# A change to a kernel

A Trainium2 kernel in Tile for eight cores. Each change is traced through the code before it is run; then its result is given, and at the end why.

## The inputs

From the reference program:

~~~python
kernel_name = 'mk_prb_d1_jaxref_r4_728603'
~~~

The reference program's inputs, by name, type and shape, before any split over the cores:

~~~text
L0_attn_x: bfloat16 [16, 1024, 256]
L0_attn_log_A: bfloat16 [256, 32]
L0_attn_B_w: bfloat16 [32, 256]
L0_attn_B_b: bfloat16 [32]
L0_attn_C_w: bfloat16 [32, 256]
L0_attn_C_b: bfloat16 [32]
L0_attn_D_skip: bfloat16 [256]
L0_attn_dt_w: bfloat16 [256, 256]
L0_attn_dt_b: bfloat16 [256]
L0_ffn_wg: bfloat16 [256, 8]
L0_ffn_w1: bfloat16 [8, 256, 1024]
L0_ffn_b1: bfloat16 [8, 1024]
L0_ffn_w2: bfloat16 [8, 1024, 256]
L0_ffn_b2: bfloat16 [8, 256]
~~~

## The kernel

This version passes the check below.

~~~python
import numpy as np
import concourse.bass as bass
import concourse.tile as tile
from concourse import mybir
from concourse.kernels.custom_comms.mesh import tile_mesh_allgather_device
BF = mybir.dt.bfloat16
F32 = mybir.dt.float32
I32 = mybir.dt.int32
U32 = mybir.dt.uint32
ACTF = mybir.ActivationFunctionType
OP = mybir.AluOpType
AX = mybir.AxisListType
NCORE = 8
S = 1024
D = 256
NST = 32
E = 8
H = 1024
NT = 16
CAP = 4096
NSLOT_T = 39
NG = 4
GN = NST // NG
def input_shard_spec():
    return {"L0_attn_x": (("core_a", "core_b", "hbm"), None, None)}
def kernel(tc: tile.TileContext, ins: dict, outs: list) -> None:
    nc = tc.nc
    x = ins["L0_attn_x"]
    out = outs[0]
    groups = [list(range(NCORE))]
    sel_d = nc.inline_tensor(
        np.kron(np.eye(4, dtype=np.float32), np.ones((1, 128), np.float32)), name="c_sel"
    )
    iota8_d = nc.inline_tensor(np.arange(8, dtype=np.float32)[None, :], name="c_iota8")
    iotaj_d = nc.inline_tensor(
        np.repeat(np.arange(40, dtype=np.float32), 8)[None, :], name="c_iotaj"
    )
    before_d = nc.inline_tensor(np.tril(np.ones((8, 8), np.float32), -1), name="c_before")
    from contextlib import ExitStack
    with ExitStack() as stk:
        cst = stk.enter_context(tc.tile_pool(name="cst", bufs=1))
        big = stk.enter_context(tc.tile_pool(name="big", bufs=1))
        tmp = stk.enter_context(tc.tile_pool(name="tmp", bufs=2))
        rep = stk.enter_context(tc.tile_pool(name="rep", bufs=GN + 2))
        lop = stk.enter_context(tc.tile_pool(name="lop", bufs=3))
        ysp = stk.enter_context(tc.tile_pool(name="ysp", bufs=2 * NG + 1))
        ffp = stk.enter_context(tc.tile_pool(name="ffp", bufs=2))
        dr = stk.enter_context(tc.tile_pool(name="dr", bufs=1, space=bass.MemoryType.DRAM))
        psU = stk.enter_context(tc.psum_pool(name="psU", bufs=2))
        psY = stk.enter_context(tc.psum_pool(name="psY", bufs=1))
        psM = stk.enter_context(tc.psum_pool(name="psM", bufs=2))
        def mtile(shape, dt=F32):
            return psM.tile(shape, dt, name="m", tag="m")
        nc.scalar.preload_act_table_set("natural_log_exp_and_others")
        x_sb = big.tile([128, NT, D], BF, name="x_sb", tag="x_sb")
        def load_x(eng, s, q):
            lo = s * 8 + q * 4
            eng.dma_start(
                out=x_sb[:, lo : lo + 4, :],
                in_=x[s, q * 512 : (q + 1) * 512, :].rearrange("(i p) d -> p i d", p=128),
            )
        load_x(nc.sync, 0, 0)
        dtw = tmp.tile([128, 2, D], BF, name="dtw", bufs=1)
        nc.scalar.dma_start(out=dtw[:], in_=ins["L0_attn_dt_w"][:, :].rearrange("(k p) d -> p k d", p=128))
        load_x(nc.scalar, 0, 1)
        bcw = tmp.tile([64, D], BF, name="bcw", bufs=1)
        nc.scalar.dma_start(out=bcw[0:32, :], in_=ins["L0_attn_B_w"][:, :])
        nc.scalar.dma_start(out=bcw[32:64, :], in_=ins["L0_attn_C_w"][:, :])
        dtb = cst.tile([128, 2], BF, name="dtb")
        nc.sync.dma_start(out=dtb[:], in_=ins["L0_attn_dt_b"][:].rearrange("(k p) -> p k", p=128))
        logA = tmp.tile([128, 2, NST], BF, name="logA", bufs=1)
        nc.sync.dma_start(out=logA[:], in_=ins["L0_attn_log_A"][:, :].rearrange("(k p) n -> p k n", p=128))
        bb = cst.tile([128, NST], BF, name="bb")
        nc.sync.dma_start(
            out=bb[:],
            in_=ins["L0_attn_B_b"][:].rearrange("(o n) -> o n", o=1).partition_broadcast(128).rearrange("p o n -> p (o n)"),
        )
        cb = cst.tile([32, 1], BF, name="cb")
        nc.sync.dma_start(out=cb[:], in_=ins["L0_attn_C_b"][:].rearrange("(p o) -> p o", o=1))
        load_x(nc.sync, 1, 0)
        load_x(nc.sync, 1, 1)
        wg = cst.tile([128, 2, E], BF, name="wg")
        nc.sync.dma_start(out=wg[:], in_=ins["L0_ffn_wg"][:, :].rearrange("(k p) e -> p k e", p=128))
        dsk = cst.tile([128, 2], BF, name="dsk")
        nc.sync.dma_start(out=dsk[:], in_=ins["L0_attn_D_skip"][:].rearrange("(k p) -> p k", p=128))
        iota8 = cst.tile([128, 8], F32, name="iota8")
        nc.sync.dma_start(out=iota8[:], in_=iota8_d[0:1, :].partition_broadcast(128).rearrange("p o e -> p (o e)"))
        iotaj = cst.tile([1, 40, 8], BF, name="iotaj")
        nc.gpsimd.memset(iotaj[:], 0.0)
        pid = nc.sync.partition_id()
        before = cst.tile([128, 8], F32, name="before")
        nc.sync.dma_start(
            out=before[:],
            in_=before_d[bass.ds(pid, 1), :].partition_broadcast(128).rearrange("p o e -> p (o e)"),
        )
        ones = cst.tile([128, 128], BF, name="ones")
        nc.gpsimd.memset(ones[:], 1.0)
        ident = cst.tile([128, 128], BF, name="ident")
        nc.gpsimd.affine_select(
            out=ident[:], in_=ones[:], pattern=[[1, 128]], compare_op=OP.is_equal, fill=0.0, base=0, channel_multiplier=-1
        )
        upper = cst.tile([128, 128], BF, name="upper")
        nc.gpsimd.affine_select(
            out=upper[:], in_=ones[:], pattern=[[1, 128]], compare_op=OP.is_gt, fill=0.0, base=0, channel_multiplier=-1
        )
        sel = cst.tile([128, 512], BF, name="sel")
        nc.gpsimd.memset(sel[:], 0.0)
        nc.gpsimd.dma_start(out=sel[0:4, :], in_=sel_d[:, :])
        nc.gpsimd.dma_start(out=iotaj[:], in_=iotaj_d[0:1, :].rearrange("o (j e) -> o j e", e=8))
        negA = cst.tile([128, 2, NST], F32, name="negA")
        dtb_f = cst.tile([128, 2], F32, name="dtb_f")
        nc.gpsimd.tensor_copy(dtb_f[:], dtb[:])
        cb_f = cst.tile([32, 1], F32, name="cb_f")
        dsk_f = cst.tile([128, 2], F32, name="dsk_f")
        diagD = cst.tile([128, 2, 128], BF, name="diagD")
        def late_consts():
            nc.gpsimd.tensor_copy(cb_f[:], cb[:])
            nc.gpsimd.tensor_scalar(negA[:], negA[:], -1.0, None, OP.mult)
            nc.gpsimd.tensor_copy(dsk_f[:], dsk[:])
            for k in range(2):
                nc.gpsimd.tensor_scalar(diagD[:, k, :], ident[:], dsk_f[:, k : k + 1], None, OP.mult)
        eps = cst.tile([128, 1], F32, name="eps")
        nc.vector.memset(eps[:], 1e-5)
        wT = cst.tile([128, 2, D], BF, name="wT")
        bcT = cst.tile([128, 2, 64], BF, name="bcT")
        pt = mtile([128, 2, D], BF)
        for k in range(2):
            for m in range(2):
                nc.tensor.transpose(pt[:, k, m * 128 : (m + 1) * 128], dtw[:, m, k * 128 : (k + 1) * 128], ident[:])
        nc.scalar.copy(wT[:], pt[:])
        pt = mtile([128, 2, 64], BF)
        for k in range(2):
            nc.tensor.transpose(pt[:, k, :], bcw[:, k * 128 : (k + 1) * 128], ident[0:64, 0:64])
        nc.scalar.copy(bcT[:], pt[:])
        mv = cst.tile([128, NT, 2], F32, name="mv")
        rstd = cst.tile([128, NT], F32, name="rstd")
        xn = big.tile([128, NT, D], BF, name="xn", tag="xn")
        xnT = big.tile([128, 2, NT * 128], BF, name="xnT")
        def stats(lo, hi):
            sts = []
            for i in range(lo, hi):
                st = tmp.tile([128, nc.vector.BN_STATS_DIM], F32, name="bnst", bufs=8)
                nc.vector.bn_stats(st[:], x_sb[:, i, :])
                sts.append(st)
            for i in range(lo, hi):
                nc.vector.bn_aggr(mv[:, i, :], sts[i - lo][:])
            lv = tmp.tile([128, 8], F32, name="lv")
            nc.scalar.activation(lv[:, 0 : hi - lo], mv[:, lo:hi, 1], ACTF.Ln, bias=eps[:])
            nc.scalar.activation(rstd[:, lo:hi], lv[:, 0 : hi - lo], ACTF.Exp, scale=-0.5)
        def normalise(lo, hi):
            for i in range(lo, hi):
                nc.vector.tensor_scalar(
                    xn[:, i, :], x_sb[:, i, :], mv[:, i, 0:1], rstd[:, i : i + 1], OP.subtract, OP.mult
                )
        def flip(dst, src, lo):
            p = mtile([128, 2, 512], BF)
            for k in range(2):
                for j in range(4):
                    nc.tensor.transpose(
                        p[:, k, j * 128 : (j + 1) * 128], src[:, lo + j, k * 128 : (k + 1) * 128], ident[:]
                    )
            nc.scalar.copy(dst[:, :, lo * 128 : (lo + 4) * 128], p[:])
        todo = {}
        def at(i, fn, *args):
            todo.setdefault(i, []).append((fn, args))
        dt = big.tile([128, 2, NT * 128], F32, name="dt")
        wTok = big.tile([128, NT, D], BF, name="wTok")
        b_sb = big.tile([128, NT, NST], BF, name="b_sb")
        c_dram = [dr.tile([NST, S], BF, name="c_dram%d" % s) for s in range(2)]
        pbs = {}
        def proj_b(s, nb):
            pb = pbs[s, nb] = mtile([128, 4, NST])
            lo = s * 8 + nb * 4
            for j in range(4):
                for k in range(2):
                    nc.tensor.matmul(
                        pb[:, j, :],
                        lhsT=xnT[:, k, (lo + j) * 128 : (lo + j + 1) * 128],
                        rhs=bcT[:, k, 0:32],
                        start=k == 0,
                        stop=k == 1,
                    )
        def bias_b(s, nb):
            lo = s * 8 + nb * 4
            nc.vector.tensor_tensor(
                b_sb[:, lo : lo + 4, :], pbs.pop((s, nb))[:], bb[:].unsqueeze(1).to_broadcast([128, 4, NST]), OP.add
            )
        def proj_c(s, nb):
            pc = mtile([32, 512])
            for k in range(2):
                nc.tensor.matmul(
                    pc[:],
                    lhsT=bcT[:, k, 32:64],
                    rhs=xnT[:, k, s * 1024 + nb * 512 : s * 1024 + (nb + 1) * 512],
                    start=k == 0,
                    stop=k == 1,
                )
            c_sb = tmp.tile([32, 512], BF, name="c_sb", tag="w")
            if s == 0:
                nc.vector.tensor_scalar(c_sb[:], pc[:], cb_f[:, 0:1], None, OP.add)
            else:
                nc.scalar.activation(c_sb[:], pc[:], ACTF.Identity, bias=cb_f[:, 0:1])
            nc.sync.dma_start(out=c_dram[s][:, nb * 512 : (nb + 1) * 512], in_=c_sb[:])
        def dt_z(s, hf, nb):
            cols = slice(s * 1024 + nb * 512, s * 1024 + (nb + 1) * 512)
            z = mtile([128, 512])
            for k in range(2):
                nc.tensor.matmul(
                    z[:], lhsT=wT[:, k, hf * 128 : (hf + 1) * 128], rhs=xnT[:, k, cols], start=k == 0, stop=k == 1
                )
            a = tmp.tile([128, 512], F32, name="sp_a")
            nc.scalar.activation(a[:], z[:], ACTF.Abs, bias=dtb_f[:, hf : hf + 1])
            return a, z
        def dt_e(hf, a, z):
            r = tmp.tile([128, 512], F32, name="sp_r")
            nc.vector.tensor_scalar(r[:], z[:], dtb_f[:, hf : hf + 1], 0.0, OP.add, OP.max)
            nc.scalar.activation(a[:], a[:], ACTF.Exp, scale=-1.0)
            nc.scalar.activation(a[:], a[:], ACTF.Ln, bias=1.0)
            return a, r
        def dt_w(s, hf, nb, eng, a, r):
            cols = slice(s * 1024 + nb * 512, s * 1024 + (nb + 1) * 512)
            eng.tensor_tensor(dt[:, hf, cols], r[:], a[:], OP.add)
            w = tmp.tile([128, 512], BF, name="w", tag="w")
            eng.tensor_tensor(w[:], dt[:, hf, cols], xnT[:, hf, cols], OP.mult)
            return w
        ZW = {}
        def dt_steps(t, s, hf, nb):
            k = (s, hf, nb)
            V = nc.vector
            def z():
                ZW[k] = dt_z(s, hf, nb)
            def e():
                ZW[k] = dt_e(hf, *ZW[k])
            def w():
                ZW[k] = dt_w(s, hf, nb, V, *ZW[k])
                cost["D"] += 1.9
            at(t, z)
            at(t + 1, e)
            at(t + 3, w)
            at(t + 4, lambda: proj_w(s, hf, nb, ZW.pop(k)))
        def proj_w(s, hf, nb, w):
            p = mtile([128, 4, 128], BF)
            for j in range(4):
                nc.tensor.transpose(p[:, j, :], w[:, j * 128 : (j + 1) * 128], ident[:])
            lo = s * 8 + nb * 4
            nc.scalar.copy(wTok[:, lo : lo + 4, hf * 128 : (hf + 1) * 128], p[:])
        y_parts = {}
        reps = {}
        cost = {"P": 0.0, "D": 0.0}
        def rep_load(s, n):
            nc.sync.dma_start(
                out=reps[s, n][0][:],
                in_=c_dram[s][n : n + 1, :].partition_broadcast(128).rearrange("p o t -> p (o t)"),
            )
        def rep_tiles(s, n, load=True):
            cr = rep.tile([128, 1024], BF, name="cr")
            dg = rep.tile([128, 8, 128], BF, name="dg")
            nc.gpsimd.affine_select(
                out=dg[:],
                in_=b_sb[:, s * 8 : (s + 1) * 8, n : n + 1].to_broadcast([128, 8, 128]),
                pattern=[[0, 8], [1, 128]],
                compare_op=OP.is_equal,
                fill=0.0,
                base=0,
                channel_multiplier=-1,
            )
            cost["P"] += 1.05
            reps[s, n] = cr, dg
            if load:
                rep_load(s, n)
        CUTS = ((0, 512), (512, 896), (896, 1024))
        units = [
            (s, g, hf, g * GN + q, 0, 1024)
            for s in range(2) for g in range(NG) for hf in range(2) for q in range(GN)
        ][: -2 * GN]
        NW = len(units)
        ends = []
        for lo, hi in CUTS:
            units += [(1, NG - 1, hf, (NG - 1) * GN + q, lo, hi) for hf in range(2) for q in range(GN)]
            ends.append(len(units) - 1)
        NU = len(units)
        carry = cst.tile([128, 2 * GN], BF, name="carry")
        def place(i):
            w = units[i][5] - units[i][4]
            per = 1024 // w
            k = 0 if i < NW else (i - NW) % per
            return i - k, per, k * w
        firsts = [i for i in range(NU) if place(i)[0] == i]
        a_at, u_at = {}, {}
        for k, f in enumerate(firsts):
            if k >= 3:
                a_at.setdefault(firsts[k - 3], []).append(f)
            if k >= 2:
                u_at.setdefault(firsts[k - 1] - 1, []).append(f)
        def shared(store, pool, i, dt_, name, bufs):
            f, per, off = place(i)
            if i == f:
                store["buf", name, f] = pool.tile([128, 1024], dt_, name=name, tag=name, bufs=bufs)
            w = units[i][5] - units[i][4]
            return store["buf", name, f][:, off : off + w]
        bufs_ = {}
        keep = {}
        def emit_k(i):
            if i in keep:
                nc.scalar.copy(*keep.pop(i))
        y_last = {}
        ab, uu, hh, hcs, ys_ps = {}, {}, {}, {}, {}
        def emit_a(i):
            if place(i)[0] != i:
                return
            for k in range(i, i + place(i)[1]):
                s, g, hf, n, lo, hi = units[k]
                t = shared(bufs_, lop, k, F32, "abar", 4)
                nc.scalar.activation(
                    t, dt[:, hf, s * 1024 + lo : s * 1024 + hi], ACTF.Exp, scale=negA[:, hf, n : n + 1]
                )
                ab[k] = t
        def emit_u(i):
            if place(i)[0] != i:
                return
            for k in range(i, i + place(i)[1]):
                s, g, hf, n, lo, hi = units[k]
                u = shared(bufs_, psU, k, F32, "u", 2)
                dg = reps[s, n][1]
                for j in range(lo // 128, hi // 128):
                    nc.tensor.matmul(
                        u[:, j * 128 - lo : (j + 1) * 128 - lo],
                        lhsT=wTok[:, s * 8 + j, hf * 128 : (hf + 1) * 128],
                        rhs=dg[:, j, :],
                        start=True,
                        stop=True,
                    )
                uu[k] = u
        def emit_s(i):
            s, g, hf, n, lo, hi = units[i]
            w = hi - lo
            h = shared(bufs_, lop, i, BF, "h", 4)
            c = hf * GN + n % GN
            nc.vector.tensor_tensor_scan(
                h, ab.pop(i), uu.pop(i), 0.0 if lo == 0 else carry[:, c : c + 1], OP.mult, OP.add
            )
            if hi < 1024:
                keep[i] = carry[:, c : c + 1], h[:, w - 1 : w]
            hh[i] = h
            cost["D"] += 0.06 + 2.133 * w / 1024
        def emit_h(i, eng):
            s, g, hf, n, lo, hi = units[i]
            hc = shared(bufs_, lop, i, BF, "hc", 4)
            eng.tensor_tensor(hc, hh.pop(i), reps[s, n][0][:, lo:hi], OP.mult)
            hcs[i] = hc
        def emit_n(i):
            s, g, hf, n, lo, hi = units[i]
            q = n - g * GN
            w = hi - lo
            blocks = [(b, min(b + 512, w)) for b in range(0, w, 512)]
            if q == 0:
                ys_ps[0] = [psY.tile([128, 512], F32, name="y%d" % nb) for nb in range(len(blocks))]
            hc = hcs.pop(i)
            for nb, (b0, b1) in enumerate(blocks):
                nc.tensor.matmul(
                    ys_ps[0][nb][:, 0 : b1 - b0], lhsT=ident[:], rhs=hc[:, b0:b1],
                    start=q == 0, stop=q == GN - 1,
                )
            if q == GN - 1:
                ys = ysp.tile([128, 1024], BF, name="ys")
                for nb, (b0, b1) in enumerate(blocks):
                    nc.scalar.copy(ys[:, b0:b1], ys_ps[0][nb][:, 0 : b1 - b0])
                if w == 1024:
                    y_parts[s, hf, g] = ys
                else:
                    for j in range(lo // 128, hi // 128):
                        y_last[hf, j] = ys[:, j * 128 - lo : (j + 1) * 128 - lo]
        gate = cst.tile([128, NT, 2], F32, name="gate")
        slot = cst.tile([128, NT, 2], I32, name="slot")
        te = cst.tile([1, 40], I32, name="te")
        xd = dr.tile([40 * 128, D], BF, name="xd")
        od = dr.tile([40 * 128, D], BF, name="od")
        R = {}
        sh = [128, NT, E]
        sh4 = [128, NT, 2, E]
        def r_tile(name, shape, dt_=F32, tag=None):
            R[name] = tmp.tile(shape, dt_, name="r_" + name, tag=tag or "r_" + name, bufs=1)
            return R[name]
        def router_0():
            zero = ffp.tile([128, 1024], BF, name="zero", tag="hT", bufs=3)
            nc.gpsimd.memset(zero[:], 0.0)
            nc.sync.dma_start(
                out=xd[:, :].rearrange("(a p b) d -> p a (b d)", p=128, b=4),
                in_=zero[:].unsqueeze(1).to_broadcast([128, 10, 1024]),
            )
            R["xT"] = big.tile([128, 2, NT * 128], BF, name="xT", tag="xT")
        def router_1():
            xT = R["xT"]
            pl = mtile([128, NT + 1, E])
            for j in range(NT):
                for k in range(2):
                    nc.tensor.matmul(
                        pl[:, j, :], lhsT=xT[:, k, j * 128 : (j + 1) * 128], rhs=wg[:, k, :], start=k == 0, stop=k == 1
                    )
            for k in range(2):
                nc.tensor.matmul(pl[:, NT, :], lhsT=ones[:], rhs=wg[:, k, :], start=k == 0, stop=k == 1)
            R["pl"] = pl
        def router_1b():
            pl = R["pl"]
            cs = r_tile("cs", [128, E])
            nc.vector.tensor_copy(cs[:], pl[:, NT, :])
            lg = r_tile("lg", sh)
            t1 = r_tile("t1", sh)
            nc.vector.tensor_tensor(
                t1[:], mv[:, :, 0:1].to_broadcast(sh), cs[:].unsqueeze(1).to_broadcast(sh), OP.mult
            )
            nc.vector.tensor_tensor(lg[:], pl[:, 0:NT, :], t1[:], OP.subtract)
            nc.vector.tensor_tensor(lg[:], lg[:], rstd[:].unsqueeze(2).to_broadcast(sh), OP.mult)
            r_tile("mx", [128, NT, 8])
            r_tile("ix", [128, NT, 8], U32)
            cost["D"] += 0.9
        def router_2(lo):
            for j in range(lo, lo + 8):
                nc.vector.max(R["mx"][:, j, :], R["lg"][:, j, :])
            for j in range(lo, lo + 8):
                nc.vector.max_index(R["ix"][:, j, :], R["mx"][:, j, :], R["lg"][:, j, :])
            cost["D"] += 1.25
        def router_3():
            mx, ix = R["mx"], R["ix"]
            ed = r_tile("ed", [128, NT])
            nc.vector.tensor_tensor(ed[:], mx[:, :, 1], mx[:, :, 0], OP.subtract)
            nc.scalar.activation(ed[:], ed[:], ACTF.Exp)
            ixf = r_tile("ixf", [128, NT, 2])
            nc.vector.tensor_copy(ixf[:], ix[:, :, 0:2])
            mask = r_tile("mask", sh4, BF)
            for k in range(2):
                nc.vector.tensor_tensor(
                    mask[:, :, k, :], iota8[:].unsqueeze(1).to_broadcast(sh),
                    ixf[:, :, k : k + 1].to_broadcast(sh), OP.is_equal,
                )
            pp = mtile([128, 2, NT, 2 * E])
            R["pp"] = pp
            mflat = mask[:].rearrange("p i k e -> p (i k e)")
            nc.tensor.matmul(pp[:, 0, :, :].rearrange("p i c -> p (i c)"), lhsT=upper[:], rhs=mflat, start=True, stop=True)
            nc.tensor.matmul(pp[:, 1, :, :].rearrange("p i c -> p (i c)"), lhsT=ones[:], rhs=mflat, start=True, stop=True)
            tot = r_tile("tot", [128, NT, 2 * E])
            pre = r_tile("pre", sh4)
            nc.scalar.copy(tot[:], pp[:, 1, :, :])
            nc.scalar.copy(pre[:].rearrange("p i k e -> p i (k e)"), pp[:, 0, :, :])
            cost["D"] += 1.0
        def router_4():
            tot, pre, ed = R["tot"], R["pre"], R["ed"]
            den = r_tile("den", [128, NT])
            nc.vector.tensor_scalar(den[:], ed[:], 1.0, None, OP.add)
            nc.vector.reciprocal(den[:], den[:])
            cum = tot
            for lv, stp in enumerate((1, 2, 4, 8)):
                nx = tmp.tile([128, NT, 2 * E], F32, name="cum%d" % (lv % 2), tag="cum%d" % (lv % 2), bufs=1)
                nc.vector.tensor_copy(nx[:, 0:stp, :], cum[:, 0:stp, :])
                nc.vector.tensor_tensor(nx[:, stp:, :], cum[:, stp:, :], cum[:, : NT - stp, :], OP.add)
                cum = nx
            grand = r_tile("grand", [128, 2, E])
            nc.vector.tensor_copy(grand[:], cum[:, NT - 1, :].rearrange("p (k e) -> p k e", k=2))
            pref = pre[:].rearrange("p i k e -> p i (k e)")
            nc.vector.tensor_tensor(pref, pref, cum[:], OP.add)
            nc.vector.tensor_tensor(pref, pref, tot[:], OP.subtract)
            every = r_tile("every", [128, 8, 2 * E])
            tile_mesh_allgather_device(
                tc, every[:], grand[:].rearrange("p k e -> p (k e)"), "R p f -> S p R f", replica_groups=groups
            )
            cost["D"] += 2.3
        def router_5():
            grand, pre, mask = R["grand"], R["pre"], R["mask"]
            ne = r_tile("ne", [128, E])
            nc.vector.tensor_tensor(ne[:], grand[:, 0, :], grand[:, 1, :], OP.add)
            nc.vector.tensor_scalar(ne[:], ne[:], 127.0, None, OP.add)
            nti = r_tile("nti", [128, E], I32)
            nc.vector.tensor_copy(nti[:], ne[:])
            nc.vector.tensor_single_scalar(nti[:], nti[:], 7, OP.arith_shift_right)
            ntf = r_tile("ntf", [128, E])
            nc.vector.tensor_copy(ntf[:], nti[:])
            one8 = r_tile("one8", [128, E])
            nc.vector.memset(one8[:], 1.0)
            inc = r_tile("inc", [128, E])
            nc.vector.tensor_tensor_scan(inc[:], one8[:], ntf[:], 0.0, OP.mult, OP.add)
            off = r_tile("off", [128, 2, E])
            nc.vector.tensor_tensor(off[:, 0, :], inc[:], ntf[:], OP.subtract)
            nc.vector.tensor_scalar(off[:, 0, :], off[:, 0, :], 128.0, None, OP.mult)
            nc.vector.tensor_tensor(off[:, 1, :], off[:, 0, :], grand[:, 0, :], OP.add)
            t2 = tmp.tile(sh4, F32, name="t2", tag="cum0", bufs=1)
            nc.vector.tensor_tensor(t2[:], pre[:], off[:].unsqueeze(1).to_broadcast(sh4), OP.add)
            nc.vector.tensor_tensor(t2[:], t2[:], mask[:], OP.mult)
            slf = r_tile("slf", [128, NT, 2])
            nc.vector.tensor_reduce(slf[:], t2[:], axis=AX.X, op=OP.add)
            nc.vector.tensor_copy(slot[:], slf[:])
            incb = r_tile("incb", [1, E], BF)
            nc.vector.tensor_copy(incb[:], inc[0:1, :])
            tge = r_tile("tge", [1, 40, 8], BF, tag="r_tot")
            nc.vector.tensor_tensor(tge[:], iotaj[:], incb[0:1, :].unsqueeze(1).to_broadcast([1, 40, 8]), OP.is_ge)
            tef = r_tile("tef", [1, 40])
            nc.vector.tensor_reduce(tef[:], tge[:], axis=AX.X, op=OP.add)
            nc.vector.tensor_scalar(tef[:], tef[:], 7.0, None, OP.min)
            nc.vector.tensor_copy(te[:], tef[:])
            cost["D"] += 3.0
        scattered = []
        def scatter(j):
            for k in range(2):
                w = nc.gpsimd.indirect_dma_start(
                    out=xd[:, :],
                    out_offset=bass.IndirectOffsetOnAxis(ap=slot[:, j, k : k + 1].bitcast(U32), axis=0),
                    in_=xn[:, j, :],
                    in_offset=None,
                )
                tc.declare_no_dep(w.ins, group="scatter", reason="the slots of two scatters differ")
                tc.add_to_no_dep_group("scatter", w.ins)
                scattered.append(w)
            cost["P"] += 1.95
        def router_6():
            every, pre, mask, ed, den = (R[k] for k in ("every", "pre", "mask", "ed", "den"))
            tv = r_tile("tv", [128, 8, 2 * E], tag="r_t1")
            nc.vector.tensor_tensor(tv[:], every[:], before[:].unsqueeze(2).to_broadcast([128, 8, 2 * E]), OP.mult)
            gp = r_tile("gp", [128, 2, E])
            nc.vector.tensor_reduce(
                gp[:].rearrange("p k e -> p (k e)"), tv[:].rearrange("p r c -> p c r"), axis=AX.X, op=OP.add
            )
            all0 = r_tile("all0", [128, E])
            nc.vector.tensor_reduce(all0[:], every[:, :, 0:E].rearrange("p r e -> p e r"), axis=AX.X, op=OP.add)
            nc.vector.tensor_tensor(gp[:, 1, :], gp[:, 1, :], all0[:], OP.add)
            nc.vector.tensor_tensor(pre[:], pre[:], gp[:].unsqueeze(1).to_broadcast(sh4), OP.add)
            nc.vector.tensor_tensor(pre[:], pre[:], mask[:], OP.mult)
            loc = r_tile("loc", [128, NT, 2])
            nc.vector.tensor_reduce(loc[:], pre[:], axis=AX.X, op=OP.add)
            nc.vector.tensor_scalar(loc[:], loc[:], float(CAP), None, OP.is_lt)
            nc.vector.tensor_tensor(gate[:, :, 0], den[:], loc[:, :, 0], OP.mult)
            nc.vector.tensor_tensor(ed[:], ed[:], den[:], OP.mult)
            nc.vector.tensor_tensor(gate[:, :, 1], ed[:], loc[:, :, 1], OP.mult)
            cost["D"] += 1.8
        w1, b1, w2, b2 = (ins["L0_ffn_" + k] for k in ("w1", "b1", "w2", "b2"))
        bias_t = [cst.tile([128, 128], BF, name="bias%d" % k) for k in range(4)]
        b2_t = [cst.tile([128, D], BF, name="b2_%d" % k) for k in range(4)]
        for t in bias_t:
            nc.gpsimd.memset(t[:], 0.0)
        F = {}
        b1r = cst.tile([64, 128], BF, name="b1r")
        nc.sync.dma_start(out=b1r[:], in_=b1[:, :].rearrange("e (k p) -> (e k) p", p=128))
        b1T = cst.tile([128, 64], F32, name="b1T")
        b1_t = [cst.tile([128, 4], F32, name="b1_%d" % k) for k in range(4)]
        def b1_flip():
            p = mtile([128, 64], BF)
            nc.tensor.transpose(p[:], b1r[:], ident[0:64, 0:64])
            nc.scalar.copy(b1T[:], p[:])
        def ffn_load(j):
            ev = nc.sync.value_load(te[0:1, j : j + 1], min_val=0, max_val=7)
            if j % 4 < 2:
                w12 = ffp.tile([128, 4096], BF, name="w12", tag="w12")
            else:
                w12 = big.tile([128, 4096], BF, name="w12", tag="xn" if j % 4 == 2 else "x_sb")
            w1s = w12[:, 0:2048].rearrange("p (k h) -> p k h", k=2)
            w2s = w12[:, 2048:4096].rearrange("p (k d) -> p k d", k=8)
            nc.sync.dma_start(out=w1s, in_=w1[bass.ds(ev, 1), :, :].rearrange("o (k p) h -> p (o k) h", p=128))
            nc.sync.dma_start(out=w2s, in_=w2[bass.ds(ev, 1), :, :].rearrange("o (k p) d -> p (o k) d", p=128))
            bs = bias_t[j % 4]
            nc.sync.dma_start(out=b1_t[j % 4][:], in_=b1T[:, bass.ds(ev * 8 + 4, 4)])
            nc.sync.dma_start(
                out=bs[0:4, :], in_=b1[bass.ds(ev, 1), 0:512].rearrange("o (k p) -> (o k) p", p=128)
            )
            nc.sync.dma_start(
                out=b2_t[j % 4][:],
                in_=b2[bass.ds(ev, 1), :].partition_broadcast(128).rearrange("p o d -> p (o d)"),
            )
            F[j] = [w1s, w2s, bs]
        G = {}
        def ffn_rows(p):
            n = min(2, NSLOT_T - 2 * p)
            xg = ffp.tile([128, 2, D], BF, name="xg", bufs=2)
            rd = nc.sync.dma_start(
                out=xg[:, 0:n, :], in_=xd[2 * p * 128 : (2 * p + n) * 128, :].rearrange("(a p) d -> p a d", p=128)
            )
            for w in scattered:
                tc.add_manual_dep(
                    rd.ins, w.ins.name,
                    mybir.DependencyInfo(mybir.DependencyClass.Sync, mybir.DependencyReason.DATA),
                    reason="rows of the slots",
                )
            G[p] = xg
        def ffn_flip(p):
            xg = G[p]
            n = min(2, NSLOT_T - 2 * p)
            t = mtile([128, 2, 2, 128], BF)
            for a in range(n):
                for k in range(2):
                    nc.tensor.transpose(t[:, a, k, :], xg[:, a, k * 128 : (k + 1) * 128], ident[:])
            xgT = ffp.tile([128, 2, 2, 128], BF, name="xgT", bufs=2)
            nc.scalar.copy(xgT[:, 0:n], t[:, 0:n])
            G[p] = xgT
        def ffn_up(j, q):
            if q == 0:
                F[j].append(ffp.tile([128, 8, 128], BF, name="hT", bufs=3))
            w1s, w2s, bs, hT = F[j]
            xgT = G[j // 2]
            p = mtile([128, 4, 128])
            if q == 0:
                nc.tensor.matmul(
                    p[:].rearrange("p a b -> p (a b)"), lhsT=bs[:, 0:128], rhs=sel[:],
                    start=True, stop=False, skip_group_check=True,
                )
            for c in range(4):
                for k in range(2):
                    nc.tensor.matmul(
                        p[:, c, :],
                        lhsT=w1s[:, k, (q * 4 + c) * 128 : (q * 4 + c + 1) * 128],
                        rhs=xgT[:, j % 2, k, :],
                        start=q == 1 and k == 0,
                        stop=k == 1 and (c == 3 or q == 1),
                        skip_group_check=True,
                    )
            if q == 0:
                nc.scalar.activation(hT[:, 0:4, :], p[:], ACTF.Relu)
            else:
                for c in range(4):
                    nc.scalar.activation(
                        hT[:, 4 + c, :], p[:, c, :], ACTF.Relu, bias=b1_t[j % 4][:, c : c + 1]
                    )
        def ffn_down(j):
            w1s, w2s, bs, hT = F.pop(j)
            p = mtile([128, D])
            for c in range(8):
                nc.tensor.matmul(p[:], lhsT=hT[:, c, :], rhs=w2s[:, c, :], start=c == 0, stop=c == 7)
            o = ffp.tile([128, D], BF, name="o_sb")
            add_b2[j] = o, p, w2s
        add_b2 = {}
        def ffn_out(j):
            o, p, w2s = add_b2.pop(j)
            nc.vector.tensor_tensor(o[:], p[:], b2_t[j % 4][:], OP.add)
            cost["D"] += 0.33
            nc.sync.dma_start(out=od[j * 128 : (j + 1) * 128, :], in_=o[:])
        of = {}
        gath = {}
        def gather(i):
            if i % 8 == 0:
                gath["all"] = big.tile([128, 16, D], BF, name="go", tag="xn" if i == 0 else "x_sb")
            for k in range(2):
                go = gath["all"][:, (i % 8) * 2 + k, :]
                nc.gpsimd.indirect_dma_start(
                    out=go,
                    out_offset=None,
                    in_=od[:, :],
                    in_offset=bass.IndirectOffsetOnAxis(ap=slot[:, i, k : k + 1].bitcast(U32), axis=0),
                )
                gath[i, k] = go
            cost["P"] += 1.95
        def begin():
            both = big.tile([128, 2, 8, D], BF, name="both", tag="xT")
            of[0], of[1] = both[:, 0, :, :], both[:, 1, :, :]
        xs = {}
        def load_again(i):
            s, j = divmod(i, 8)
            xs[i] = ffp.tile([128, D], BF, name="xs")
            nc.sync.dma_start(out=xs[i][:], in_=x[s, j * 128 : (j + 1) * 128, :])
        def stem(i, more):
            s, j = divmod(i, 8)
            gs = range(NG) if s == 0 else range(NG - 1)
            p = mtile([128, D])
            nc.tensor.matmul(p[:], lhsT=ident[:], rhs=xs.pop(i)[:], start=True, stop=False, skip_group_check=True)
            if more:
                nc.tensor.matmul(p[:], lhsT=ident[:], rhs=of[s][:, j, :], start=False, stop=False, skip_group_check=True)
            for hf in range(2):
                nc.tensor.matmul(
                    p[:, hf * 128 : (hf + 1) * 128], lhsT=xnT[:, hf, i * 128 : (i + 1) * 128], rhs=diagD[:, hf, :],
                    start=False, stop=False, skip_group_check=True,
                )
            for hf in range(2):
                for g in gs:
                    nc.tensor.matmul(
                        p[:, hf * 128 : (hf + 1) * 128],
                        lhsT=y_parts[s, hf, g][:, j * 128 : (j + 1) * 128],
                        rhs=ident[:],
                        start=False, stop=hf == 1 and g == gs[-1], skip_group_check=True,
                    )
            nc.scalar.copy(of[s][:, j, :], p[:])
        def experts(i, more):
            s, j = divmod(i, 8)
            p = mtile([128, D])
            if more:
                nc.tensor.matmul(p[:], lhsT=ident[:], rhs=of[s][:, j, :], start=True, stop=False, skip_group_check=True)
            for k in range(2):
                go = gath.pop((i, k))
                dgt = ffp.tile([128, 128], BF, name="dgt", bufs=4)
                nc.scalar.activation(dgt[:], ident[:], ACTF.Copy, scale=gate[:, i, k : k + 1])
                nc.tensor.matmul(
                    p[:], lhsT=dgt[:], rhs=go, start=k == 0 and not more, stop=k == 1, skip_group_check=True
                )
            nc.scalar.copy(of[s][:, j, :], p[:])
        def total_last(j):
            p = mtile([128, D])
            nc.tensor.matmul(p[:], lhsT=ident[:], rhs=of[1][:, j, :], start=True, stop=False, skip_group_check=True)
            for hf in range(2):
                nc.tensor.matmul(
                    p[:, hf * 128 : (hf + 1) * 128],
                    lhsT=y_last[hf, j],
                    rhs=ident[:],
                    start=False, stop=hf == 1, skip_group_check=True,
                )
            nc.scalar.copy(of[1][:, j, :], p[:])
        def send(s, j0, n):
            every = ffp.tile([128, NCORE, n * D], BF, name="every", tag="w12")
            tile_mesh_allgather_device(
                tc, every[:], of[s][:, j0 : j0 + n, :].rearrange("p j d -> p (j d)"),
                "R p f -> S p R f", replica_groups=groups,
            )
            o4 = out[:, :, :].rearrange("(r s) (j p) d -> s j p r d", s=2, p=128)
            for q in range(n):
                nc.sync.dma_start(out=o4[s, j0 + q], in_=every[:, :, q * D : (q + 1) * D])
        ET = mybir.EngineType
        R0 = 3
        F0 = R0 + 29
        def when(i):
            return sum(2.5 if k < NW else 0.13 + 2.67 * (units[k][5] - units[k][4]) / 1024 for k in range(min(i, NU))) + (
                2.0 * max(0, i - NU)
            )
        def after(i, us):
            k = i
            while when(k) < when(i) + us:
                k += 1
            return k
        dt_steps(0, 0, 1, 0)
        dt_steps(1, 0, 1, 1)
        at(0, stats, 8, 12)
        at(1, stats, 12, 16)
        at(3, normalise, 8, 12)
        at(4, normalise, 12, 16)
        at(R0, router_0)
        at(R0 + 14, b1_flip)
        for q in range(4):
            at(R0 + q, lambda q=q: flip(R["xT"], x_sb, q * 4))
        at(R0 + 4, router_1)
        at(R0 + 5, router_1b)
        at(R0 + 5, flip, xnT, xn, 8)
        at(R0 + 6, router_2, 0)
        at(R0 + 7, flip, xnT, xn, 12)
        at(R0 + 7, router_2, 8)
        at(R0 + 8, router_3)
        at(R0 + 9, router_4)
        at(R0 + 10, router_5)
        for j in range(NT):
            at(R0 + 11 + (j * 4) // 5, scatter, j)
        at(R0 + 16, router_6)
        steps = R0 + 9
        for hf in range(2):
            for nb in range(2):
                dt_steps(steps, 1, hf, nb)
                steps += 2
        for nb in range(2):
            at(steps + 2 * nb, proj_b, 1, nb)
            at(steps + 2 * nb + 1, bias_b, 1, nb)
            at(steps + 4 + nb, proj_c, 1, nb)
        for j in range(NSLOT_T):
            f = F0 + 2 * j
            if j % 2 == 0:
                at(f - 4, ffn_rows, j // 2)
                at(f - 2, ffn_flip, j // 2)
            at(f - 3, ffn_load, j)
            at(f, ffn_up, j, 0)
            at(f + 1, ffn_up, j, 1)
            at(f + 3, ffn_down, j)
            at(f + 4, ffn_out, j)
        G0 = F0 + 2 * NSLOT_T + 4
        at(65, begin)
        for j in range(8):
            at(65 + (3 * j) // 2, load_again, j)
            at(67 + (3 * j) // 2, stem, j, False)
        for j in range(8):
            at(112 + j, load_again, 8 + j)
            at(114 + j, stem, 8 + j, False)
        done = [after(G0, 1.95 * (j + 1) + 4.5) for j in range(NT)]
        for j in range(NT):
            at(G0 + j, gather, j)
            at(done[j], experts, j, True)
        for pr in range(4):
            at(max(done[2 * pr + 1] + 2, G0 + 10 + 3 * pr), send, 0, 2 * pr, 2)
        for (lo, hi), e in zip(CUTS, ends):
            e = max(e + 3, done[7 + hi // 128] + 1)
            for j in range(lo // 128, hi // 128):
                at(e, total_last, j)
            for j in range(lo // 128, hi // 128, 2):
                at(e + 1, send, 1, j, min(2, hi // 128 - j))
        with tc.manual_schedule(engines={ET.PE, ET.Activation, ET.DVE, ET.Pool}):
            V = nc.vector
            stats(0, 4)
            normalise(0, 4)
            flip(xnT, xn, 0)
            nc.scalar.activation(negA[:], logA[:], ACTF.Exp)
            late_consts()
            stats(4, 8)
            normalise(4, 8)
            z00 = dt_e(0, *dt_z(0, 0, 0))
            w00 = dt_w(0, 0, 0, V, *z00)
            flip(xnT, xn, 4)
            proj_b(0, 0)
            bias_b(0, 0)
            proj_c(0, 0)
            proj_w(0, 0, 0, w00)
            z01 = dt_z(0, 0, 1)
            proj_b(0, 1)
            z01 = dt_e(0, *z01)
            bias_b(0, 1)
            proj_c(0, 1)
            w01 = dt_w(0, 0, 1, V, *z01)
            for n in range(GN):
                rep_tiles(0, n, load=False)
            emit_a(0)
            proj_w(0, 0, 1, w01)
            emit_u(0)
            emit_a(1)
            for n in range(GN):
                rep_load(0, n)
            emit_u(1)
            emit_a(2)
            cost["P"] = 4.0
            cost["D"] = 0.0
            late = []
            lag = []
            for i in range(NU):
                w = (units[i][5] - units[i][4]) / 1024
                emit_s(i)
                for fn in late:
                    fn()
                late = []
                if cost["P"] + 2.08 * w <= cost["D"] + 1.0 and i < G0 - 2:
                    emit_h(i, nc.gpsimd)
                    cost["P"] += 0.07 + 2.01 * w
                else:
                    late.append(lambda i=i: emit_h(i, nc.vector))
                    cost["D"] += 0.07 + 0.54 * w
                if i >= 2:
                    emit_n(i - 2)
                for f in u_at.get(i, []):
                    emit_u(f)
                q = i % (2 * GN)
                nxt = i // (2 * GN) + 1
                if nxt < 2 * NG:
                    s2, g2 = divmod(nxt, NG)
                    if 5 <= q < 7:
                        rep_tiles(s2, g2 * GN + q - 5)
                    elif 9 <= q < 15:
                        rep_tiles(s2, g2 * GN + q - 7)
                work = todo.pop(i, [])
                for fn, args in work[:1]:
                    fn(*args)
                for f in a_at.get(i, []):
                    emit_a(f)
                emit_k(i - 1)
                for fn, args in work[1:]:
                    fn(*args)
            for fn in late:
                fn()
            emit_n(NU - 2)
            emit_n(NU - 1)
            for i in sorted(todo):
                for fn, args in todo[i]:
                    fn(*args)
~~~

## The check

Each version is built for the chip and then run in the instruction-level simulator with its race detector on. The run must end, and the outputs must be finite and agree with the reference within bounds. A version can fail by a data race, a semaphore race, a deadlock, NaN or inf, wrong values, a read of memory that it has not written, or a refusal by the build. The simulator fills memory that was never written with NaN and refuses most reads of bytes that still belong to an earlier tile. Tile gives a tile its slot at its first write; tiles of one tag take their slots in the order in which the code first writes them, while other ready work may be reordered; a deadlock over slots is found when the kernel is built.

## Change 1, to the kernel above

~~~diff
--- before.py
+++ after.py
@@ -3,6 +3,7 @@
 import concourse.tile as tile
 from concourse import mybir
 from concourse.kernels.custom_comms.mesh import tile_mesh_allgather_device
+from concourse.replica_groups import CoreAddress, get_dma_mask_from_physical, logical_to_physical_core_id
 BF = mybir.dt.bfloat16
 F32 = mybir.dt.float32
 I32 = mybir.dt.int32
@@ -28,6 +29,7 @@
     x = ins["L0_attn_x"]
     out = outs[0]
     groups = [list(range(NCORE))]
+    ET = mybir.EngineType
     sel_d = nc.inline_tensor(
         np.kron(np.eye(4, dtype=np.float32), np.ones((1, 128), np.float32)), name="c_sel"
     )
@@ -697,16 +699,28 @@
                     start=False, stop=hf == 1, skip_group_check=True,
                 )
             nc.scalar.copy(of[1][:, j, :], p[:])
+        o4 = out[:, :, :].rearrange("(r s) (j p) d -> s j p r d", s=2, p=128)
         def send(s, j0, n):
             every = ffp.tile([128, NCORE, n * D], BF, name="every", tag="w12")
-            tile_mesh_allgather_device(
-                tc, every[:], of[s][:, j0 : j0 + n, :].rearrange("p j d -> p (j d)"),
-                "R p f -> S p R f", replica_groups=groups,
-            )
-            o4 = out[:, :, :].rearrange("(r s) (j p) d -> s j p r d", s=2, p=128)
-            for q in range(n):
-                nc.sync.dma_start(out=o4[s, j0 + q], in_=every[:, :, q * D : (q + 1) * D])
-        ET = mybir.EngineType
+            src = of[s][:, j0 : j0 + n, :].rearrange("p j d -> p (j d)")
+            with tc.collective(
+                replica_groups=groups, shared_outs=[every[:]], sems=1, alternate_barrier_sems=True
+            ) as cc:
+                for arm in tc.SwitchCoreId([ET.Pool, ET.SP], n=512):
+                    rank = arm.logical % NCORE
+                    chip = [
+                        logical_to_physical_core_id(arm.logical - rank + r, arm.node_id_4) for r in range(NCORE)
+                    ]
+                    masks = [get_dma_mask_from_physical(c, chip[0]) for c in chip]
+                    home = CoreAddress.from_physical(chip[0])
+                    cc.remote_dma(
+                        every[:, rank, :], src, remote_sem=cc.sems[0],
+                        pid=home.pnc, routing_id=home.rid, dma_engine_mask=masks[rank],
+                    )
+                    if rank == 0:
+                        cc.wait_inc(cc.sems[0], sum(bin(m).count("1") for m in masks), acquire=[every[:]])
+                        for q in range(n):
+                            nc.sync.dma_start(out=o4[s, j0 + q], in_=every[:, :, q * D : (q + 1) * D])
         R0 = 3
         F0 = R0 + 29
         def when(i):
~~~

### Trace

1. The diff, hunk by hunk.
   - Imports: adds `CoreAddress`, `get_dma_mask_from_physical` and `logical_to_physical_core_id`.
   - `ET = mybir.EngineType` moves from below `send` to the top of `kernel`.
   - `o4`, a view of `out`, moves out of `send` to the level just before it.
   - `send`: the all-gather is replaced by a `tc.collective` with one semaphore. Per-core arms run on Pool and SP. Each arm issues one remote DMA into `every[:, rank, :]` of the core `chip[0]`, and the wait and output DMAs exist only under `if rank == 0`. It touches tag `w12`, `of[s]`, `cc.sems[0]`, the barrier semaphores and `out`.

2. Names. Is `ET` bound before each use? It is bound at the top of `kernel`. It is used by `tc.SwitchCoreId([ET.Pool, ET.SP], n=512)` inside `send` and by `tc.manual_schedule(engines={ET.PE, ...})`, both later. `o4` depends only on `out`, which is bound at the start. `src` is local to each call. No name is read early.

3. Shapes. The calls to `send` are `send(0, 2*pr, 2)` for pr 0 to 3 and then `send(1, j, ...)` over CUTS.
   - Cut (0, 512) gives j = 0 and 2, both with n = 2.
   - Cut (512, 896) gives j = 4 with min(2, 7-4) = 2 and j = 6 with min(2, 1) = 1.
   - Cut (896, 1024) gives j = 7 with n = 1.

   That is nine sends. For n = 2, `every` is [128, 8, 512] BF, 8192 bytes per partition, equal to the `w12` tile of 4096 BF elements. `src` is [128, 512] and `every[:, rank, :]` is [128, 512]. For n = 1 both are [128, 256]. Nothing grows.

4. Coverage of `every` on the home core. Does every slice get written before it is read? `rank = arm.logical % NCORE` takes 0 to 7 across the group, and each arm writes its own `every[:, rank, :]` at `home`. Rank 0 sends to itself by the same line. The eight slices 0, 1, ..., 7 are disjoint, and the output read `every[:, :, q*D:(q+1)*D]` takes all eight, so coverage is complete. The old pattern "R p f -> S p R f" had the same layout, with the source rank as the middle axis.

5. The address. `chip` is built from `arm.logical - rank + r`, so for logical 5 it is the physical ids of logical 0 to 7, and for logical 13 those of 8 to 15. `chip[0]` is the group's first core in both. Every arm in one group therefore names the same destination, and `masks` is the same list in each arm.

6. The wait count. Rank r sends with `dma_engine_mask=masks[r]`. The wait expects `sum(bin(m).count("1") for m in masks)`, one increment per engine named in each sender's mask. The Trainium skill's DMA page says each participating engine's last descriptor is a strongly ordered +1 that lands after that engine's data, and that only the full count means all data landed. The wait takes the sum over all eight senders, so no partial count meets it. Whether the remote path posts exactly one per mask bit is in the helper, which is not printed. The expression is consistent with the masks passed on each side.

7. Order between the wait and the output read. `acquire=[every[:]]` attaches the wait to the tile, and the `nc.sync.dma_start` lines follow in the same arm on SP, an engine that the switch includes. The DMA read of `every` is a tracked access after that acquire.

8. Slot reuse on the home core. Tag `w12` has two slots. The first sends follow `ffn_load` tiles in that tag, whose last reader is `ffn_down`. Could rank 5 write into a slot that rank 0 still uses? `shared_outs=[every[:]]` declares the tile as remotely written, so the collective's barrier covers readiness. Send 2 takes the slot of send 0, and on rank 0 that slot is free only after its output DMAs have read it. A rank that runs ahead has to wait for rank 0's readiness, so the home slot is protected.

9. Barrier semaphores. Previously each core waited for data from all eight; now ranks 1 to 7 wait for none. With `alternate_barrier_sems=True`, can a signal of send k+2 satisfy a wait of send k? Take rank 3 slow at send k and rank 5 ahead. Rank 5 reaches k+2 only after the barrier of k+1, which needs rank 3's signal for k+1. If rank 3 signals k+1 after its own wait for k, two alternating semaphores suffice. Pool is under `manual_schedule`, so its instructions keep written order and the arms of successive sends follow each other. If the collective raises its ready signals ahead of that order, the margin would be gone; that code is not printed. The data semaphore raises a related question, whether send k+1 may increment before rank 0's wait for k. Each `tc.collective` asks for its own `sems=1`; the allocation is likewise unprinted. This stays a residual risk, not a shown fault.

10. Sources. `of[s][:, j0:j0+n, :]` is last written by `experts` for s = 0 or `total_last` for s = 1, before the matching `send`: `done[2*pr+1] + 2` or later for s = 0, `e + 1` after `e` for s = 1. Nothing rewrites those columns afterwards, so a DMA still reading them on a non-home rank is harmless. Operands are SBUF on both ends, with no cast, and no PSUM is involved.

11. The output. Who writes `out` on ranks 1 to 7? No line does; the former loop ran on all eight cores, and the new one only under `rank == 0`. On rank 0 the nine sends cover s = 0, j 0 to 7 and s = 1, j 0 to 7 for all r, so its `out` is complete. If the comparison takes every core's copy, seven hold unwritten bytes, which is NaN. `input_shard_spec` shards only `x` and says nothing of the output; which copies are compared is not printed.

12. Hangs. Ranks 1 to 7 have no data wait, and rank 0's wait depends on sends that need only the barrier. No cycle appears. The Trainium skill's hang page warns that crossbar transposes in flight with remote writes can hang. This kernel transposes on TensorE only.

13. Weighing. Nothing printed shows a certain fault: counts, shapes, slices and slots agree. The two open risks are unwritten outputs on seven cores (NaN, if compared) and the barrier's alternation without the old data wait. The riskiest new access is the output read of `every` on rank 0, closed by `wait_inc` over the full mask sum with `acquire=[every[:]]`. The forecast leans narrowly to a pass, as a gather to the one core whose copy is taken as the result.

Verdict before the run: it passes the check (chance of passing: 57 in 100).

### Result

The version passed the check.

## Why change 1 passed

A near version read memory that it had not written, or went out of bounds:

~~~text
concourse.bass_interp.WorkerFailure: Worker process crashed during simulation: 3 (exit code 1), 5 (exit code 1), 6 (exit code 1), 7 (exit code 1), 8 (exit code 1)
Worker 3 raised RuntimeError: Attempt to read data for sbuf tensor every_5800 (id: 825) accessed memory that's potentially conflicting with
- w12_5018 (line 552, id: 723)
(The other workers' errors are in this exception's `raised`, and on stderr.)
~~~

From that version to this one:

~~~diff
--- before.py
+++ after.py
@@ -700,4 +700,5 @@
                 )
             nc.scalar.copy(of[1][:, j, :], p[:])
+        o4 = out[:, :, :].rearrange("(r s) (j p) d -> s j p r d", s=2, p=128)
         def send(s, j0, n):
             every = ffp.tile([128, NCORE, n * D], BF, name="every", tag="w12")
@@ -706,5 +707,5 @@
                 replica_groups=groups, shared_outs=[every[:]], sems=1, alternate_barrier_sems=True
             ) as cc:
-                for arm in tc.SwitchCoreId([ET.Pool], n=512):
+                for arm in tc.SwitchCoreId([ET.Pool, ET.SP], n=512):
                     rank = arm.logical % NCORE
                     chip = [
@@ -719,7 +720,6 @@
                     if rank == 0:
                         cc.wait_inc(cc.sems[0], sum(bin(m).count("1") for m in masks), acquire=[every[:]])
-            o4 = out[:, :, :].rearrange("(r s) (j p) d -> s j p r d", s=2, p=128)
-            for q in range(n):
-                nc.sync.dma_start(out=o4[s, j0 + q], in_=every[:, :, q * D : (q + 1) * D])
+                        for q in range(n):
+                            nc.sync.dma_start(out=o4[s, j0 + q], in_=every[:, :, q * D : (q + 1) * D])
         R0 = 3
         F0 = R0 + 29
~~~

`every` on a core is filled only by the remote DMAs aimed at it, and all eight arms aim at `chip[0]`. On ranks 1 to 7 no line writes that core's `every`, whose slot under tag `w12` was used earlier by an `ffn_load` tile.

The easiest place to break is therefore the read `every[:, :, q * D : (q + 1) * D]`. Here the loop `for q in range(n)` stands under `if rank == 0:`, after `cc.wait_inc(..., acquire=[every[:]])`, and `ET.SP` in the switch lets the SP queue take the arm. The wait itself holds no engine; it makes this core's later reads of `every` wait for the count. Only the home core reads, after the eight slices arrive.

The near version had the loop after the join, so all eight cores read. Worker 3 stopped there: the read of `every_5800` met bytes "potentially conflicting with" `w12_5018`. The crashed list has five workers; which rank each is, the message does not say, and likely all are ranks other than 0.

The deciding rule comes from the check, as the message shows it for this read: the simulator refuses most reads of bytes that still belong to an earlier tile. The passing kernel before the change gathered into every core's `every`, so the same loop was sound there.

The trace in hindsight. The forecast was right. Steps 4 and 13 decided it: the eight arms fill slices 0 to 7 at `home`, and the output read waits through `acquire=[every[:]]`. What the trace never asked is what ranks 1 to 7 would read if the loop stood outside the arm; step 11 came closest, noting that they write no `out`. The pass settles that doubt for this check: `out` left unwritten on seven cores is accepted. It also settles, for the simulator, the doubts of steps 6 and 9 on the helper's increments and the alternating semaphores, and agrees with step 8 on readiness; all three rested on lines not printed. Which copies of `out` are compared stays unprinted.

To carry over. When a gather to all cores becomes a push to one home core, check that every later read of the receive tile is confined to that core's arm, on an engine the switch includes.
